# A change to a kernel

A Trainium2 kernel in Tile. Each change is traced through the code before it is run; then its result is given, and at the end why.

## The inputs

From the reference program:

~~~python
kernel_name = 'mk_recurrent_d1_jaxref_r4_dee1c3'
_drawn_inputs = setup_inputs
def setup_inputs(seed: int=0):
    np.random.seed(seed)
    _w = jnp.asarray
    def _L0_attn_setup():
        import jax, jax.numpy as jnp
        import numpy as np
        B, S, H = (4, 512, 512)
        key = jax.random.key(seed)
        k1, k2, k3 = jax.random.split(key, 3)
        xav_qkv = float(np.sqrt(6.0 / (H + 3 * H)))
        xav_out = float(np.sqrt(6.0 / (H + H)))
        return {'hidden_states': jax.random.normal(k1, (B, S, H), dtype=jnp.float32), 'w_qkv': jax.random.uniform(k2, (3 * H, H), minval=-xav_qkv, maxval=xav_qkv, dtype=jnp.float32), 'b_qkv': jnp.zeros((3 * H,), dtype=jnp.float32), 'w_out': jax.random.uniform(k3, (H, H), minval=-xav_out, maxval=xav_out, dtype=jnp.float32), 'b_out': jnp.zeros((H,), dtype=jnp.float32)}
    _L0_attn_in = _L0_attn_setup()
    def _L0_ffn_setup():
        import jax, jax.numpy as jnp
        import numpy as np
        TOP_K = 2
        EPS = 1e-06
        key = jax.random.key(seed)
        ks = jax.random.split(key, 5)
        B, S, D, E = (4, 512, 512, 8)
        sd = 1.0 / np.sqrt(D)
        return {'x': jax.random.normal(ks[0], (B, S, D), jnp.float32), 'router_w': jax.random.normal(ks[1], (D, E), jnp.float32) * sd, 'router_b': jnp.zeros((E,), jnp.float32), 'expert_w': jax.random.normal(ks[2], (E, D, D), jnp.float32) * sd, 'expert_b': jnp.zeros((E, D), jnp.float32), 'proj_w': jax.random.normal(ks[3], (D, D), jnp.float32) * sd, 'proj_b': jnp.zeros((D,), jnp.float32), 'norm_w': jnp.ones((D,), jnp.float32)}
    _L0_ffn_in = _L0_ffn_setup()
    _d = {'L0_attn_hidden_states': _L0_attn_in['hidden_states'], 'L0_attn_w_qkv': _L0_attn_in['w_qkv'], 'L0_attn_b_qkv': _L0_attn_in['b_qkv'], 'L0_attn_w_out': _L0_attn_in['w_out'], 'L0_attn_b_out': _L0_attn_in['b_out'], 'L0_ffn_router_w': _L0_ffn_in['router_w'], 'L0_ffn_router_b': _L0_ffn_in['router_b'], 'L0_ffn_expert_w': _L0_ffn_in['expert_w'], 'L0_ffn_expert_b': _L0_ffn_in['expert_b'], 'L0_ffn_proj_w': _L0_ffn_in['proj_w'], 'L0_ffn_proj_b': _L0_ffn_in['proj_b'], 'L0_ffn_norm_w': _L0_ffn_in['norm_w']}
    _x0 = _d['L0_attn_hidden_states']
    _d['L0_attn_hidden_states'] = jax.random.normal(jax.random.fold_in(jax.random.key(seed), 1), (2, 1024, 512), dtype=_x0.dtype)
    del _x0
    return _d
def setup_inputs(seed=0):
    import zlib
    import numpy as np
    out = dict(_drawn_inputs(seed))
    spreads = {'L0_attn_b_qkv': (0.0, 0.1),
     'L0_attn_b_out': (0.0, 0.1),
     'L0_ffn_router_b': (0.0, 0.446),
     'L0_ffn_expert_b': (0.0, 0.8),
     'L0_ffn_proj_b': (0.0, 0.387),
     'L0_ffn_norm_w': (1.0, 0.2)}
    factors = {}
    for name, (base, spread) in spreads.items():
        noise = np.random.default_rng([zlib.crc32(name.encode()), seed]).standard_normal(out[name].shape)
        drawn = base * np.exp(spread * noise) if base else spread * noise
        out[name] = jnp.asarray(drawn.astype(out[name].dtype))
    for name, factor in factors.items():
        out[name] = (out[name] * factor).astype(out[name].dtype)
    return out
~~~

## The kernel

This version passes the check below.

~~~python
import math
from contextlib import ExitStack
import concourse.bass as bass
import concourse.tile as tile
from concourse import mybir
from concourse.bass import ds, ts
from concourse.masks import make_identity
from concourse._compat import with_exitstack
FP = mybir.dt.float32
BF = mybir.dt.bfloat16
I32 = mybir.dt.int32
AF = mybir.ActivationFunctionType
ALU = mybir.AluOpType
AX = mybir.AxisListType
ENG = mybir.EngineType
PSUM = bass.MemoryType.PSUM
DRAM = bass.MemoryType.DRAM
P = 128
LN_EPS = 1e-5
RMS_EPS = 1e-6
LOWEST = -3.0e38
@with_exitstack
def kernel_body(
    ctx: ExitStack,
    tc: tile.TileContext,
    hidden: bass.AP,
    w_qkvT: bass.AP,
    b_qkv: bass.AP,
    w_outT: bass.AP,
    b_out: bass.AP,
    router_w: bass.AP,
    router_b: bass.AP,
    expert_w: bass.AP,
    expert_b: bass.AP,
    proj_w: bass.AP,
    proj_b: bass.AP,
    norm_w: bass.AP,
    out: bass.AP,
):
    nc = tc.nc
    B, S, H = hidden.shape
    E = router_w.shape[1]
    KC = H // P
    NTOK = B * S
    NT = NTOK // P
    ST = S // P
    G = 4
    SH = S // 512
    NS = 2 * NT + E - 1
    NSP = NS + 1
    scale = 1.0 / math.sqrt(H)
    x_d = hidden.rearrange("b (t p) h -> p (b t) h", p=P)
    out_d = out.rearrange("b (t p) h -> p (b t) h", p=P)
    const = ctx.enter_context(tc.tile_pool(name="const", bufs=1))
    keep = ctx.enter_context(tc.tile_pool(name="keep", bufs=1))
    dram = ctx.enter_context(tc.tile_pool(name="dram", bufs=1, space=DRAM))
    ps_mm = ctx.enter_context(tc.tile_pool(name="ps_mm", bufs=4, space=PSUM))
    def pool(name, bufs=1, side="left", **where):
        guard = tc.tile_pool(name=name, bufs=bufs, side=side, reuse_waits="tile", **where)
        return guard, guard.__enter__()
    ps_guard, ps_big = pool("ps_big", bufs=2, space=PSUM)
    def close(guard):
        guard.__exit__(None, None, None)
    free = set()
    def traced():
        return nc.cur_bb.bb.instructions
    def keep_order():
        last = {}
        for ins in traced():
            if ins.name in free:
                continue
            if ins.engine in last:
                tc.add_manual_dep(
                    ins,
                    last[ins.engine],
                    mybir.DependencyInfo(
                        mybir.DependencyClass.NoSync, mybir.DependencyReason.DATA
                    ),
                    reason="written order",
                )
            last[ins.engine] = ins.name
    pe, dve, act, gps, sp = nc.tensor, nc.vector, nc.scalar, nc.gpsimd, nc.sync
    QP = P // 4
    def put(d, rows):
        sp.dma_start(d.rearrange("q p f -> p q f"), rows.rearrange("p (q f) -> p q f", q=4))
    def take(z, d):
        sp.dma_start(z.rearrange("p i f -> p (i f)"), d.rearrange("q (a i) f -> (q a) (i f)", i=4))
    def turn(dst, z, order="(a i)"):
        dve.transpose(
            dst.rearrange(f"p j {order} -> p i j a", a=QP),
            z.rearrange("p i (j b) -> p i j b", b=QP),
        )
    def spread(eng, z, rows):
        for q in range(4):
            eng.dma_start(
                z[ts(q, QP)], rows[:, ts(q, P)].rearrange("(i a) f -> a i f", a=QP)
            )
    def turn_w(dst, z):
        for r in range(KC):
            dve.transpose(
                dst[:, :, ts(r, P)].rearrange("p j (i a) -> p i j a", a=QP),
                z[:, ts(r, 4), :].rearrange("p i (j b) -> p i j b", b=QP),
            )
    def in_turn(a):
        return a.rearrange("p (q j b) -> p j q b", q=4, b=QP)
    def own(a):
        return a.rearrange("p (j q b) -> p j q b", q=4, b=QP)
    xnT = [keep.tile([P, KC, S], FP, tag=f"xnT{b}", name=f"xnT{b}") for b in range(B)]
    vo = [keep.tile([P, ST, H], FP, tag=f"vo{b}", name=f"vo{b}") for b in range(B)]
    wqk = keep.tile([P, KC, H], FP, name="wqk")
    PW = 2 * P
    NPB = ST // 2
    qT = keep.tile([P, NPB, KC, PW], FP, name="qT")
    wqkT = qT.rearrange("p k c f -> p (k c f)").rearrange("p (n f) -> p n f", f=H)
    xn_d = dram.tile([NTOK, H], FP, name="xn_d")
    ho_d = dram.tile([NS * P, H], FP, name="ho_d")
    raw_guard, raw = pool("raw", side="right")
    ln_guard, ln = pool("ln")
    E1 = E + 1
    HH = H // 2
    rwvo = ln.tile([P, KC, H + E1], FP, name="rwvo")
    rw = rwvo[:, :, HH : HH + E1]
    halves = ((0, HH), (HH + E1, HH))
    x = {}
    def load_x(t):
        x[t] = ln.tile([P, H], FP, tag="x", name=f"x{t}", bufs=8)
        sp.dma_start(x[t], x_d[:, t, :])
    wv_in = raw.tile([P, KC, H], FP, name="wv_in")
    wZ = [raw.tile([P, H // QP, P], FP, tag=f"wZ{i}", name=f"wZ{i}") for i in range(2)]
    wo = raw.tile([P, KC, H], FP, name="wo")
    bqkv = const.tile([P, 3, KC], FP, name="bqkv")
    bqk = const.tile([P, 2, KC], FP, name="bqk")
    def load_wv(c):
        sp.dma_start(wv_in[:, c, :], w_qkvT[ts(c, P), ts(2, H)])
    def load_wo(n):
        sp.dma_start(
            wo[:, :, ts(n, HH)], w_outT[:, ts(n, HH)].rearrange("(c p) h -> p c h", p=P)
        )
    act.dma_start(bqkv, b_qkv.rearrange("p (i c) -> p i c", i=3))
    act.dma_start(rw[:, :, 0:E], router_w.rearrange("(c p) e -> p c e", p=P))
    load_wv(0)
    load_wo(0)
    for c in range(1, KC):
        load_wv(c)
    for t in range(2):
        load_x(t)
    load_wo(1)
    spread(sp, wZ[0], w_qkvT[:, ts(0, H)])
    for t in range(2, 8):
        load_x(t)
    ident = const.tile([P, P], FP, name="ident")
    make_identity(nc, ident)
    for q in range(4):
        for j in range(KC):
            gps.tensor_copy(bqk[ts(q, QP), :, j], bqkv[ts(j, QP), 0:2, q])
    ln_eps = const.tile([P, 1], FP, name="ln_eps")
    gps.memset(ln_eps, LN_EPS)
    rms_eps = const.tile([P, 1], FP, name="rms_eps")
    gps.memset(rms_eps, RMS_EPS)
    order = const.tile([P, E], FP, name="order")
    for e in range(E):
        gps.memset(order[:, e : e + 1], float(E - e))
    ones = const.tile([P, P], FP, name="ones")
    gps.memset(ones, 1.0)
    rb = const.tile([P, E1], FP, name="rb")
    gps.dma_start(rb[:, 0:E], router_b.partition_broadcast(P))
    bo = const.tile([P, H], FP, name="bo")
    mv = const.tile([P, NT, 2], FP, name="mv")
    std = const.tile([P, NT], FP, name="std")
    rstd = const.tile([P, NT], FP, name="rstd")
    shift = const.tile([P, NT], FP, name="shift")
    lg1 = const.tile([P, NT, E1], FP, name="lg1")
    lg = lg1[:, :, 0:E]
    ssq = const.tile([P, NT], FP, name="ssq")
    rms = const.tile([P, NT], FP, name="rms")
    rrms = const.tile([P, NT], FP, name="rrms")
    u = const.tile([P, KC], FP, name="u")
    csc = const.tile([P, NT], FP, name="csc")
    wp = const.tile([P, 2, 2, NT], FP, name="wp")
    wgt, pos = wp[:, 0], wp[:, 1]
    tok = const.tile([P, NSP], I32, name="tok")
    wgt_m = const.tile([P, 2, NT], FP, name="wgt_m")
    posi_m = const.tile([P, 2, NT], I32, name="posi_m")
    esl = const.tile([P, NSP], I32, name="esl")
    upper = const.tile([P, P], FP, name="upper")
    gps.memset(upper, 1.0)
    gps.affine_select(
        out=upper, in_=upper, pattern=[[1, P]], base=0, channel_multiplier=-1,
        compare_op=ALU.is_gt, fill=0.0,
    )
    iota = const.tile([P, P], FP, name="iota")
    gps.iota(
        iota, [[1, P]], base=0, channel_multiplier=0, allow_small_or_imprecise_dtypes=True
    )
    mixed = const.tile([P, QP, 4], FP, name="mixed")
    gps.iota(
        mixed, [[1, QP], [QP, 4]], base=0, channel_multiplier=0,
        allow_small_or_imprecise_dtypes=True,
    )
    number = const.tile([P, 1], FP, name="number")
    gps.iota(
        number, [[0, 1]], base=0, channel_multiplier=1, allow_small_or_imprecise_dtypes=True
    )
    mix = const.tile([P, P], FP, name="mix")
    gps.tensor_scalar(mix, mixed.rearrange("p a i -> p (a i)"), number, None, ALU.is_equal)
    tpart = const.tile([P, 2, NT, 2], FP, name="tpart")
    gps.iota(
        tpart[:, :, :, 0], [[0, 2], [1, NT]], base=0, channel_multiplier=0,
        allow_small_or_imprecise_dtypes=True,
    )
    gps.iota(
        tpart[:, :, :, 1], [[0, 2], [0, NT]], base=0, channel_multiplier=1,
        allow_small_or_imprecise_dtypes=True,
    )
    carry = const.tile([P, E, NT], FP, name="carry")
    gps.memset(carry, 1.0)
    gps.memset(carry[:, :, 0:1], 0.0)
    def weighted(w_, bias, name):
        s_ = raw.tile([P, H], FP, tag="s", name=name, bufs=3)
        for c in range(KC):
            b_ = bias[:, c : c + 1]
            if c:
                dve.scalar_tensor_tensor(s_, w_[:, c, :], b_, s_, ALU.mult, ALU.add)
            else:
                dve.tensor_scalar(s_, w_[:, c, :], b_, None, ALU.mult)
        return s_
    def columns(s_, name):
        ps = ps_mm.tile([P, 512], FP, tag="mm", name=name)
        for c in range(KC):
            pe.matmul(
                ps[:, c : c + 1], lhsT=s_[:, ts(c, P)], rhs=ones[:, 0:1], start=True, stop=True
            )
        return ps[:, 0:KC]
    DIRECT = 4
    def norm(g):
        gs = ts(g, 2)
        two = (2 * g, 2 * g + 1)
        for t in two:
            st = ln.tile([P, 6], FP, tag="bnst", name=f"bnst{t}", bufs=4)
            dve.bn_stats(st, x[t])
            dve.bn_aggr(mv[:, t, :], st)
        act.activation(
            std[:, gs], mv[:, gs, 1:2].rearrange("p t o -> p (t o)"), AF.Sqrt, bias=ln_eps
        )
        dve.reciprocal(rstd[:, gs], std[:, gs])
        dve.scalar_tensor_tensor(
            shift[:, gs], mv[:, gs, 0:1].rearrange("p t o -> p (t o)"), -1.0, rstd[:, gs],
            ALU.mult, ALU.mult,
        )
        for t in two:
            scaled = dict(bias=shift[:, t : t + 1], scale=rstd[:, t : t + 1])
            if t < DIRECT:
                xw[t] = raw.tile([P, H], FP, tag="xw", name=f"xw{t}", bufs=DIRECT)
                act.activation(xw[t], x[t], AF.Identity, **scaled)
            xn_[t] = ln.tile([P, H], FP, tag="xn", name=f"xn{t}", bufs=5)
            act.activation(in_turn(xn_[t]), own(x[t]), AF.Identity, **scaled)
        if two[0] >= DIRECT:
            for t in two:
                xs[t] = dram.tile([4, P, P], FP, tag="xn_s", name=f"xn_s{t}", bufs=6)
                put(xs[t], xn_[t])
        for t in two:
            if t + 8 < NT:
                load_x(t + 8)
        for t in two:
            sp.dma_start(xn_d[ts(t, P), :], xn_[t])
        if two[0] >= DIRECT:
            for t in two:
                xz[t] = ln.tile([P, 4, P], FP, tag="xz", name=f"xz{t}", bufs=6)
                take(xz[t], xs.pop(t))
    xs, xz, xn_, xw = {}, {}, {}, {}
    def turn_x(t):
        dst = xnT[t // ST][:, :, ts(t % ST, P)]
        if t >= DIRECT:
            turn(dst, xz.pop(t))
            return
        ps = ps_mm.tile([P, 512], FP, tag="mm", name=f"xt{t}").rearrange(
            "p (j f) -> p j f", j=KC
        )
        for j in range(KC):
            pe.transpose(ps[:, j, :], xw[t][:, ts(j, P)], ident)
        dve.tensor_copy(dst, ps)
    wvT = {}
    def turn_wv(c):
        ps = ps_mm.tile([P, 512], FP, tag="mm", name=f"wvt{c}").rearrange(
            "p (o f) -> p o f", o=KC
        )
        for oc in range(KC):
            pe.transpose(ps[:, oc, :], wv_in[:, c, ts(oc, P)], ident)
        wvT[c] = raw.tile([P, KC, P], FP, name=f"wvT{c}")
        dve.tensor_copy(wvT[c], ps)
    def product_vo(n, hc):
        at_, size = halves[n]
        ps = ps_mm.tile([P, 512], FP, tag="mm", name=f"pvo{hc}_{n}")
        for c in range(KC):
            pe.matmul(
                ps[:, :size],
                lhsT=wvT[hc][:, c, :],
                rhs=wo[:, c, ts(n, HH)],
                start=(c == 0),
                stop=(c == KC - 1),
            )
        act.copy(rwvo[:, hc, at_ : at_ + size], ps[:, :size])
    turn_wv(0)
    turn_wv(1)
    for hc in range(KC):
        product_vo(0, hc)
        if hc + 2 < KC:
            turn_wv(hc + 2)
        if hc == 2:
            norm(0)
    turn_w(wqkT[:, 0:KC], wZ[0])
    product_vo(1, 0)
    norm(1)
    bb = raw.tile([P, KC], FP, name="bb")
    dve.tensor_tensor(bb, bqkv[:, 0, :], bqkv[:, 1, :], ALU.mult)
    product_vo(1, 1)
    sq_ = weighted(wqkT[:, 0:KC], bqk[:, 1], "sq")
    product_vo(1, 2)
    norm(2)
    product_vo(1, 3)
    pbb = ps_mm.tile([P, 512], FP, tag="mm", name="pbb")
    pe.matmul(pbb[:, 0:KC], lhsT=ones, rhs=bb, start=True, stop=True)
    dve.tensor_reduce(rb[:, E:E1], pbb[:, 0:KC], AX.X, ALU.add)
    turn_x(0)
    turn_x(1)
    dve.tensor_copy(rw[:, :, E], columns(sq_, "pw"))
    for t in range(NT):
        if t % 2 == 0 and t + 6 < NT:
            norm(t // 2 + 3)
        if t + 2 < NT:
            turn_x(t + 2)
        pv = ps_big.tile([P, 2, 512], FP, tag="big", name=f"pv{t}")
        for n, cols in enumerate((ds(0, HH + E1), ds(HH + E1, HH))):
            for c in range(KC):
                pe.matmul(
                    pv[:, n, : HH + E1 * (1 - n)],
                    lhsT=xnT[t // ST][:, c, ts(t % ST, P)],
                    rhs=rwvo[:, c, cols],
                    start=(c == 0),
                    stop=(c == KC - 1),
                )
        dst = vo[t // ST][:, t % ST, :].rearrange("p (n f) -> p n f", n=2)
        act.copy(dst, pv[:, :, 0:HH])
        dve.tensor_tensor(lg1[:, t, :], pv[:, 0, HH : HH + E1], rb, ALU.add)
        if t == 1:
            spread(sp, wZ[1], w_qkvT[:, ts(1, H)])
        if t == 2:
            gps.dma_start(bo, b_out.partition_broadcast(P))
        if t == 4:
            turn_w(wqkT[:, KC:], wZ[1])
        if t == 6:
            sk_ = weighted(wqkT[:, KC:], bqk[:, 0], "sk")
        if t == 8:
            vb = weighted(wo, bqkv[:, 2], "vb")
        if t == 9:
            dve.tensor_copy(u, columns(sk_, "pu"))
        if t == 11:
            pvb = ps_mm.tile([P, 512], FP, tag="mm", name="pvb")
            pe.matmul(pvb, lhsT=ones, rhs=vb, start=True, stop=True)
            dve.tensor_tensor(bo, pvb, bo, ALU.add)
            close(raw_guard)
            ew_guard, ewp = pool("ew", side="right")
            ew = ewp.tile([P, E, KC, H], FP, name="ew")
        if t == 12:
            for e in range(E):
                sp.dma_start(ew[:, e], expert_w[e].rearrange("(c p) f -> p c f", p=P))
    close(ln_guard)
    eb_guard, ebp = pool("eb", side="right")
    eb = ebp.tile([P, E, H], FP, name="eb")
    sp.dma_start(eb, expert_b.partition_broadcast(P))
    def queries(oc):
        ps = ps_big.tile([P, SH, 512], FP, tag="big", name=f"pq{oc}")
        for half in range(SH):
            for c in range(KC):
                pe.matmul(
                    ps[:, half, :],
                    lhsT=wqk[:, c, ts(oc, P)],
                    rhs=xnT[0][:, c, ts(half, 512)],
                    start=(c == 0),
                    stop=(c == KC - 1),
                )
        act.activation(
            qT[:, :, oc, :],
            ps.rearrange("p a (k f) -> p (a k) f", f=PW),
            AF.Identity,
            bias=u[:, oc : oc + 1],
        )
    def queries_of(k, bank):
        for oc in range(KC):
            ps = bank(f"pr{k}_{oc}")
            for c in range(KC):
                pe.matmul(
                    ps[:, :PW],
                    lhsT=wqk[:, c, ts(oc, P)],
                    rhs=xnT[1][:, c, ts(k, PW)],
                    start=(c == 0),
                    stop=(c == KC - 1),
                )
            act.activation(qT[:, k, oc, :], ps[:, :PW], AF.Identity, bias=u[:, oc : oc + 1])
    def product(hc):
        ps = ps_mm.tile([P, 512], FP, tag="mm", name=f"pqk{hc}")
        for c in range(KC):
            pe.matmul(
                ps,
                lhsT=wqkT[:, c, ts(hc, P)],
                rhs=wqkT[:, KC + c, :],
                start=(c == 0),
                stop=(c == KC - 1),
            )
        act.copy(wqk[:, hc, :], ps)
    rt_guard, rt = pool("rt")
    def bc(a):
        return a.unsqueeze(2).to_broadcast([P, NT, E])
    hot = rt.tile([P, 2, NT, E], FP, name="hot")
    def first_max(src, n):
        m = rt.tile([P, NT], FP, name=f"m{n}")
        dve.tensor_reduce(m, src, AX.X, ALU.max)
        key = rt.tile([P, NT, E], FP, name=f"key{n}")
        dve.tensor_tensor(key, src, bc(m), ALU.is_equal)
        dve.tensor_tensor(
            key, key, order.unsqueeze(1).to_broadcast([P, NT, E]), ALU.mult
        )
        km = rt.tile([P, NT], FP, name=f"km{n}")
        dve.tensor_reduce(km, key, AX.X, ALU.max)
        dve.tensor_tensor(hot[:, n], key, bc(km), ALU.is_equal)
        return m
    m1 = first_max(lg, 0)
    rest = rt.tile([P, NT, E], FP, name="rest")
    dve.scalar_tensor_tensor(rest, hot[:, 0], LOWEST, lg, ALU.mult, ALU.add)
    m2 = first_max(rest, 1)
    ex = rt.tile([P, NT], FP, name="ex")
    dve.tensor_tensor(ex, m2, m1, ALU.subtract)
    act.activation(ex, ex, AF.Exp)
    both = rt.tile([P, E, NT], FP, name="both")
    dve.tensor_tensor(both.rearrange("p e t -> p t e"), hot[:, 0], hot[:, 1], ALU.add)
    upto = rt.tile([P, E, NT], FP, name="upto")
    def flat(a):
        return a.rearrange("p a b -> p (a b)")
    dve.tensor_tensor_scan(flat(upto), flat(carry), flat(both), 0.0, ALU.mult, ALU.add)
    before = rt.tile([P, E, NT], FP, name="before")
    dve.tensor_tensor(before, upto, both, ALU.subtract)
    product(0)
    product(1)
    pk = ps_mm.tile([P, 512], FP, tag="mm", name="pk")
    pe.matmul(pk[:, 0:E], lhsT=ones, rhs=upto[:, :, NT - 1], start=True, stop=True)
    pr_ = ps_mm.tile([P, 512], FP, tag="mm", name="prank")
    pe.matmul(pr_[:, : E * NT], lhsT=upper, rhs=flat(both), start=True, stop=False)
    pe.matmul(pr_[:, : E * NT], lhsT=ones, rhs=flat(before), start=False, stop=True)
    cnt = rt.tile([P, E], I32, name="cnt")
    dve.tensor_scalar(cnt, pk[:, 0:E], float(P - 1), None, ALU.add)
    dve.tensor_scalar(cnt, cnt, 7, None, ALU.logical_shift_right)
    nsl = rt.tile([P, E], FP, name="nsl")
    dve.tensor_copy(nsl, cnt)
    end = rt.tile([P, E], FP, name="end")
    dve.tensor_tensor_scan(end, ones[:, 0:E], nsl, 0.0, ALU.mult, ALU.add)
    first = rt.tile([P, E], FP, name="first")
    dve.tensor_tensor(first, end, nsl, ALU.subtract)
    dve.tensor_scalar(first, first, float(P), None, ALU.mult)
    row = rt.tile([P, E, NT], FP, name="row")
    dve.tensor_tensor(
        row,
        pr_[:, : E * NT].rearrange("p (e t) -> p e t", e=E),
        first.unsqueeze(2).to_broadcast([P, E, NT]),
        ALU.add,
    )
    for n in range(2):
        dve.tensor_tensor(
            hot[:, n], hot[:, n], row.rearrange("p e t -> p t e"), ALU.mult
        )
    dve.tensor_reduce(pos, hot, AX.X, ALU.add)
    loi = rt.tile([P, 2, NT], I32, name="loi")
    dve.tensor_copy(loi, pos)
    dve.tensor_scalar(loi, loi, P - 1, None, ALU.bitwise_and)
    lo = rt.tile([P, 2, NT], FP, name="lo")
    dve.tensor_copy(lo, loi)
    hi = rt.tile([P, 2, NT], FP, name="hi")
    dve.tensor_tensor(hi, pos, lo, ALU.subtract)
    dve.tensor_scalar(hi, hi, 1.0 / P, None, ALU.mult)
    tsel = rt.tile([P, 2 * NT, 2, NSP], BF, name="tsel")
    hsel = rt.tile([P, 2 * NT, NSP], BF, name="hsel")
    dve.tensor_tensor(
        hsel,
        iota[:, 0:NSP].unsqueeze(1).to_broadcast([P, 2 * NT, NSP]),
        flat(hi).unsqueeze(2).to_broadcast([P, 2 * NT, NSP]),
        ALU.is_equal,
    )
    tp = tpart.rearrange("p n t k -> p (n t) k")
    for k in range(2):
        dve.tensor_tensor(
            tsel[:, :, k, :],
            hsel,
            tp[:, :, k].unsqueeze(2).to_broadcast([P, 2 * NT, NSP]),
            ALU.mult,
        )
    product(2)
    product(3)
    queries(0)
    pt_ = ps_mm.tile([P, 512], FP, tag="mm", name="ptok")
    LG = 8
    for g in range(2 * NT // LG):
        lsel = rt.tile([P, LG, P], BF, tag="lsel", name=f"lsel{g}", bufs=4)
        dve.tensor_tensor(
            lsel,
            mixed.rearrange("p a i -> p (a i)").unsqueeze(1).to_broadcast([P, LG, P]),
            flat(lo)[:, ts(g, LG)].unsqueeze(2).to_broadcast([P, LG, P]),
            ALU.is_equal,
        )
        for j in range(LG):
            i = g * LG + j
            pe.matmul(
                pt_[:, : 2 * NSP],
                lhsT=lsel[:, j, :],
                rhs=tsel[:, i].rearrange("p k s -> p (k s)"),
                start=(i == 0),
                stop=(i == 2 * NT - 1),
            )
    tk = rt.tile([P, 2, NSP], FP, name="tk")
    dve.tensor_copy(tk.rearrange("p k s -> p (k s)"), pt_[:, : 2 * NSP])
    dve.scalar_tensor_tensor(
        tok, tk[:, 0, :], float(P), tk[:, 1, :], ALU.mult, ALU.add
    )
    past = rt.tile([P, NSP, E], FP, name="past")
    dve.tensor_tensor(
        past,
        iota[:, 0:NSP].unsqueeze(2).to_broadcast([P, NSP, E]),
        end.unsqueeze(1).to_broadcast([P, NSP, E]),
        ALU.is_ge,
    )
    npast = rt.tile([P, NSP], FP, name="npast")
    dve.tensor_reduce(npast, past, AX.X, ALU.add)
    dve.tensor_scalar(esl, npast, float(E - 1), None, ALU.min)
    den2 = rt.tile([P, NT], FP, name="den2")
    dve.tensor_scalar(den2, ex, 1.0, None, ALU.add)
    dve.reciprocal(wgt[:, 0], den2)
    dve.tensor_tensor(wgt[:, 1], ex, wgt[:, 0], ALU.mult)
    dve.tensor_scalar(csc, lg1[:, :, E], scale, None, ALU.mult)
    close(rt_guard)
    queries(1)
    pm = ps_mm.tile([P, 512], FP, tag="mm", name="pm")
    pe.matmul(
        pm[:, : 4 * NT], lhsT=mix, rhs=wp.rearrange("p k n t -> p (k n t)"), start=True, stop=True
    )
    pm_ = pm[:, : 4 * NT].rearrange("p (k n t) -> p k n t", k=2, n=2)
    dve.tensor_copy(wgt_m, pm_[:, 0])
    dve.tensor_copy(posi_m, pm_[:, 1])
    for oc in range(2, KC):
        queries(oc)
    pw_guard, pwp = pool("pw")
    pw = pwp.tile([P, KC, H], FP, name="pw")
    mo_guard, mo = pool("mo", bufs=3)
    LR = 8
    regs, xg, xs, sz, gT = {}, {}, {}, {}, {}
    def expert_of(s):
        if s % LR == 0:
            n = min(LR, NS - s)
            was = len(traced())
            _, got = nc.values_load_multi_w_load_instructions(
                esl[0:1, s : s + n],
                engines=(ENG.PE, ENG.DVE),
                min_val=0,
                max_val=E - 1,
                skip_runtime_bounds_check_because="a count of comparisons, held below E",
            )
            regs.update({s + i: r for i, r in enumerate(got)})
            free.update(ins.name for ins in traced()[was:])
        return regs.pop(s)
    def gather(s):
        xg[s] = mo.tile([P, H], FP, tag="xg", name=f"xg{s}")
        gps.indirect_dma_start(
            out=xg[s],
            out_offset=None,
            in_=xn_d,
            in_offset=bass.IndirectOffsetOnAxis(ap=tok[:, s : s + 1], axis=0),
        )
    def put_s(s):
        xs[s] = dram.tile([4, P, P], FP, tag="xs", name=f"xs{s}", bufs=4)
        put(xs[s], xg.pop(s))
    def take_s(s):
        sz[s] = mo.tile([P, 4, P], FP, tag="sz", name=f"sz{s}")
        take(sz[s], xs.pop(s))
    def turn_s(s):
        gT[s] = mo.tile([P, KC, P], FP, tag="gT", name=f"gT{s}", bufs=2)
        turn(gT[s], sz.pop(s), "(i a)")
    def expert(s):
        r = expert_of(s)
        ph = ps_mm.tile([P, 512], FP, tag="mm", name=f"ph{s}")
        g_ = gT.pop(s)
        for c in range(KC):
            pe.matmul(
                ph,
                lhsT=g_[:, c, :],
                rhs=ew[:, ds(r, 1), c, :].rearrange("p e f -> p (e f)"),
                start=(c == 0),
                stop=(c == KC - 1),
            )
        h = mo.tile([P, H], FP, tag="h", name=f"h{s}")
        dve.tensor_tensor(
            h, ph, eb[:, ds(r, 1), :].rearrange("p e f -> p (e f)"), ALU.add
        )
        act.activation(h, h, AF.Silu)
        act.dma_start(ho_d[ts(s, P), :], h)
    steps = ((gather, 4), (put_s, 3), (take_s, 2), (turn_s, 1), (expert, 0))
    def pipeline(steps, i, n):
        for step, lead in steps:
            if 0 <= i + lead < n:
                step(i + lead)
    for s in range(-steps[0][1], NS):
        pipeline(steps, s, NS)
        if s == LR:
            for q in range(4):
                sp.dma_start(
                    pw[ts(q, QP)], proj_w[ts(q, P), :].rearrange("(j b) f -> b j f", b=QP)
                )
    close(mo_guard)
    close(eb_guard)
    close(ew_guard)
    KH = KC // 2
    NP = NT // 2
    at_guard, at = pool("at", bufs=2)
    cm_guard, cm = pool("cm", bufs=2)
    pb = cm.tile([P, H], FP, name="pb", bufs=1)
    nw = cm.tile([P, H], FP, name="nw", bufs=1)
    hg, cs, cz, ct, xr, y = {}, {}, {}, {}, {}, {}
    ps_, pz, pT, den, rden, base = {}, {}, {}, {}, {}, {}
    sw, tw = {}, {}
    def left(k):
        a_ = qT[:, k % NPB]
        return [a_[:, ds(h * KH, KH), ts(i, P)] for i in range(2) for h in range(2)]
    def right(b):
        return [xnT[b][:, ds(h * KH, KH), ts(n, 512)] for h in range(2) for n in range(2)]
    def sum_left(k):
        a11, a12, a21, a22 = left(k)
        w_ = at.tile([P, 3, KH, P], FP, tag="sw", name=f"sw{k}")
        s2, s3, s4 = (w_[:, i] for i in range(3))
        gps.tensor_tensor(s3, a11, a21, ALU.subtract)
        gps.tensor_tensor(a21, a21, a22, ALU.add)
        gps.tensor_tensor(s2, a21, a11, ALU.subtract)
        gps.tensor_tensor(s4, a12, s2, ALU.subtract)
        sw[k] = a21, s2, s3, s4
    def sum_right(b):
        b11, b12, b21, b22 = right(b)
        w_ = at.tile([P, 3, KH, 512], FP, tag="tw", name=f"tw{b}", bufs=1)
        t2, t3, t4 = (w_[:, i] for i in range(3))
        dve.tensor_tensor(t3, b22, b12, ALU.subtract)
        dve.tensor_tensor(b12, b12, b11, ALU.subtract)
        dve.tensor_tensor(t2, b22, b12, ALU.subtract)
        dve.tensor_tensor(t4, b21, t2, ALU.subtract)
        tw[b] = b12, t2, t3, t4
    def fetch(t):
        hg[t] = []
        for n in range(2):
            g_ = cm.tile([P, H], FP, tag=f"hg{n}", name=f"hg{n}_{t}")
            gps.indirect_dma_start(
                out=g_,
                out_offset=None,
                in_=ho_d,
                in_offset=bass.IndirectOffsetOnAxis(ap=posi_m[:, n, t : t + 1], axis=0),
            )
            hg[t].append(g_)
    def combine(t):
        a_, b_ = hg.pop(t)
        act.activation(a_, a_, AF.Copy, scale=wgt_m[:, 0, t : t + 1])
        cb = cm.tile([P, H], FP, tag="cb", name=f"cb{t}")
        dve.scalar_tensor_tensor(cb, b_, wgt_m[:, 1, t : t + 1], a_, ALU.mult, ALU.add)
        cs[t] = dram.tile([4, P, P], FP, tag="cs", name=f"cs{t}", bufs=4)
        put(cs[t], cb)
    def take_c(t):
        cz[t] = cm.tile([P, 4, P], FP, tag="cz", name=f"cz{t}")
        take(cz[t], cs.pop(t))
    def fetch_x(t):
        xr[t] = cm.tile([P, H], FP, tag="xr", name=f"xr{t}")
        sp.dma_start(xr[t], xn_d[ts(t, P), :])
    def turn_c(t):
        ct[t] = cm.tile([P, KC, P], FP, tag="ct", name=f"ct{t}")
        turn(ct[t], cz.pop(t), "(i a)")
    def add_b(t):
        gps.tensor_tensor(in_turn(xr[t]), in_turn(xr[t]), own(pb), ALU.add)
    def project(t):
        po = ps_mm.tile([P, 512], FP, tag="mm", name=f"po{t}")
        c_ = ct.pop(t)
        for c in range(KC):
            pe.matmul(
                po, lhsT=c_[:, c, :], rhs=pw[:, c, :], start=(c == 0), stop=(c == KC - 1)
            )
        y[t] = cm.tile([P, H], FP, tag="y", name=f"y{t}", bufs=4)
        dve.tensor_tensor(own(y[t]), own(po), in_turn(xr.pop(t)), ALU.add)
        act.activation(po, y[t], AF.Square, accum_out=ssq[:, t : t + 1])
    def gates(ts_):
        g_ = ds(ts_[0], len(ts_))
        act.activation(rms[:, g_], ssq[:, g_], AF.Sqrt, bias=rms_eps, scale=1.0 / H)
        dve.reciprocal(rrms[:, g_], rms[:, g_])
        for t in ts_:
            base[t] = cm.tile([P, H], FP, tag="base", name=f"base{t}", bufs=4)
            sp.dma_start(base[t], x_d[:, t, :])
            dve.scalar_tensor_tensor(y[t], y[t], rrms[:, t : t + 1], nw, ALU.mult, ALU.mult)
            act.activation(y[t], y[t], AF.Silu)
            bg = cm.tile([P, H], FP, tag="bg", name=f"bg{t}", bufs=1)
            gps.tensor_tensor(bg, bo, y[t], ALU.mult)
            gps.tensor_tensor(base[t], base[t], bg, ALU.add)
    def softmax(t, sc):
        nm = at.tile([P, 1], FP, tag="nm", name=f"nm{t}")
        dve.tensor_reduce(nm, sc, AX.X, ALU.max)
        ct_ = csc[:, t : t + 1]
        dve.tensor_scalar(nm, nm, -scale, ct_, ALU.mult, ALU.subtract)
        dve.tensor_tensor(nm, nm, ct_, ALU.add)
        pr = at.tile([P, S], FP, tag="pr", name=f"pr{t}")
        den[t] = at.tile([P, 1], FP, tag="den", name=f"den{t}", bufs=4)
        act.activation(in_turn(pr), own(sc), AF.Exp, bias=nm, scale=scale, accum_out=den[t])
        ps_[t] = dram.tile([4, P, 2 * P], FP, tag="ps", name=f"ps{t}", bufs=4)
        put(ps_[t], pr)
    def inverse(t):
        rden[t] = at.tile([P, 1], FP, tag="rden", name=f"rden{t}", bufs=4)
        dve.reciprocal(rden[t], den.pop(t))
    def scores(t):
        sc = ps_big.tile([P, SH, 512], FP, tag="big", name=f"sc{t}")
        for half in range(SH):
            for c in range(KC):
                pe.matmul(
                    sc[:, half, :],
                    lhsT=qT[:, t // 2 % NPB, c, ts(t % 2, P)],
                    rhs=xnT[t // ST][:, c, ts(half, 512)],
                    start=(c == 0),
                    stop=(c == KC - 1),
                )
        softmax(t, sc.rearrange("p a f -> p (a f)"))
    def pair_scores(k):
        a11, a12, a21, a22 = left(k)
        b11, b12, b21, b22 = right(k // NPB)
        (s1, s2, s3, s4), (t1, t2, t3, t4) = sw.pop(k), tw[k // NPB]
        sc = at.tile([P, 2, 2, 512], FP, tag="sc", name=f"sc{k}", bufs=1)
        c11, c12, c21, c22 = (sc[:, i, n] for i in range(2) for n in range(2))
        def times(l_, r_):
            ps = ps_s.tile([P, 512], FP, tag="s", name=f"pp{k}")
            for c in range(KH):
                pe.matmul(
                    ps, lhsT=l_[:, c, :], rhs=r_[:, c, :], start=(c == 0), stop=(c == KH - 1)
                )
            return ps
        def plus(dst, ps, other):
            dve.tensor_tensor(dst, ps, other, ALU.add)
        act.copy(c11, times(a11, b11))
        yield
        plus(c12, times(s2, t2), c11)
        yield
        plus(c21, times(s3, t3), c12)
        yield
        p5 = times(s1, t1)
        plus(c22, p5, c21)
        plus(c12, p5, c12)
        yield
        plus(c21, times(a22, t4), c21)
        yield
        p3 = times(s4, b22)
        softmax(2 * k + 1, sc[:, 1].rearrange("p n f -> p (n f)"))
        plus(c12, p3, c12)
        yield
        plus(c11, times(a12, b21), c11)
        softmax(2 * k, sc[:, 0].rearrange("p n f -> p (n f)"))
        yield
    def take_p(t):
        pz[t] = at.tile([P, 4, 2 * P], FP, tag="pz", name=f"pz{t}")
        take(pz[t], ps_.pop(t))
    def turn_p(t):
        pT[t] = at.tile([P, ST, P], FP, tag="pT", name=f"pT{t}")
        turn(pT[t], pz.pop(t))
    def attend(t, widths):
        b, qt = divmod(t, ST)
        p_, g_, x_, r_ = pT.pop(t), y.pop(t), base.pop(t), rden.pop(t)
        o = at.tile([P, H], FP, tag="o", name=f"o{t}")
        at_ = 0
        for w_ in widths:
            cols = ds(at_, w_)
            po = ps_mm.tile([P, 512], FP, tag="mm", name=f"so{t}_{at_}")
            for kt in range(ST):
                pe.matmul(
                    po[:, :w_],
                    lhsT=p_[:, kt, :],
                    rhs=vo[b][:, kt, cols],
                    start=(kt == 0),
                    stop=(kt == ST - 1),
                )
            o_ = o[:, cols]
            dve.scalar_tensor_tensor(o_, po[:, :w_], r_, g_[:, cols], ALU.mult, ALU.mult)
            dve.tensor_tensor(o_, o_, x_[:, cols], ALU.add)
            sp.dma_start(out_d[:, t, cols], o_)
            at_ += w_
    def both_of(step, k):
        if k < NP:
            for t in (2 * k, 2 * k + 1):
                step(t)
    both_of(fetch, 0)
    sum_left(1)
    scores(0)
    both_of(combine, 0)
    both_of(fetch, 1)
    take_p(0)
    scores(1)
    close(ps_guard)
    ps_guard, ps_s = pool("ps_s", bufs=4, space=PSUM)
    both_of(take_c, 0)
    both_of(fetch_x, 0)
    sp.dma_start(pb, proj_b.partition_broadcast(P))
    take_p(1)
    sp.dma_start(nw, norm_w.partition_broadcast(P))
    sum_right(0)
    both_of(inverse, 0)
    queries_of(0, lambda name: ps_mm.tile([P, 512], FP, tag="mm", name=name))
    for k in range(NP):
        more = k + 1 < NP
        if more:
            n = pair_scores(k + 1)
            if k:
                both_of(turn_c, k + 1)
                both_of(add_b, k + 1)
                if k + 2 < NP:
                    sum_left(k + 2)
            next(n)
            next(n)
            if k == 0:
                both_of(combine, 1)
                both_of(take_c, 1)
            next(n)
            turn_p(2 * k)
            next(n)
            if k == 0:
                both_of(turn_c, 0)
                both_of(add_b, 0)
            next(n)
            turn_p(2 * k + 1)
            next(n)
            next(n)
            if k == 0:
                both_of(turn_c, 1)
                sum_left(2)
                both_of(fetch, 2)
            if k + 1 < NPB:
                queries_of(k + 1, lambda name: ps_s.tile([P, 512], FP, tag="s", name=name))
            both_of(combine, k + 2)
            if k == 0:
                both_of(project, 0)
                both_of(fetch_x, 1)
                both_of(add_b, 1)
            both_of(project, k + 1)
            both_of(fetch, k + 3)
            both_of(inverse, k + 1)
            both_of(take_p, k + 1)
            gates(range(0, 4) if k == 0 else (2 * k + 2, 2 * k + 3))
            both_of(take_c, k + 2)
            both_of(fetch_x, k + 2)
            if k + 2 == NPB:
                sum_right(1)
        else:
            turn_p(2 * k + 1)
        attend(2 * k, (H,))
        if k + 2 == NP:
            turn_p(2 * k + 2)
        attend(2 * k + 1, (H,) if more else (HH, P, P))
    for guard in (cm_guard, at_guard, pw_guard, ps_guard):
        close(guard)
    keep_order()
_INS = [
    "L0_attn_hidden_states",
    "L0_attn_w_qkv",
    "L0_attn_b_qkv",
    "L0_attn_w_out",
    "L0_attn_b_out",
    "L0_ffn_router_w",
    "L0_ffn_router_b",
    "L0_ffn_expert_w",
    "L0_ffn_expert_b",
    "L0_ffn_proj_w",
    "L0_ffn_proj_b",
    "L0_ffn_norm_w",
]
def kernel(**inputs):
    import numpy as _np
    import concourse.bacc as _bacc
    import concourse.tile as _tile
    from concourse import mybir as _mybir
    from concourse.bass_utils import run_bass_kernel_spmd as _run
    laid = {n: _np.asarray(inputs[n]) for n in _INS}
    laid["L0_attn_w_qkv"] = laid["L0_attn_w_qkv"].T
    laid["L0_attn_w_out"] = laid["L0_attn_w_out"].T
    laid["L0_attn_b_qkv"] = laid["L0_attn_b_qkv"].reshape(-1, 128).T
    nc = _bacc.Bacc("TRN2", target_bir_lowering=False, num_devices=1)
    arrays, args = {}, []
    for name in _INS:
        a = _np.ascontiguousarray(laid[name])
        arrays[f"in_{name}_dram"] = a
        args.append(
            nc.dram_tensor(
                f"in_{name}_dram", a.shape, _mybir.dt.from_np(a.dtype), kind="ExternalInput"
            ).ap()
        )
    shape = inputs["L0_attn_hidden_states"].shape
    args.append(
        nc.dram_tensor(
            "out_0_dram", shape, _mybir.dt.from_np(_np.dtype("float32")), kind="ExternalOutput"
        ).ap()
    )
    with _tile.TileContext(nc) as tc:
        kernel_body(tc, *args)
    r = _run(nc, [arrays], core_ids=[0])
    return r.results[0]["out_0_dram"]
~~~

## The check

Each version is built for the chip and then run in the instruction-level simulator with its race detector on. The run must end, and the outputs must be finite and agree with the reference within bounds. A version can fail by a data race, a semaphore race, a deadlock, NaN or inf, wrong values, a read of memory that it has not written, or a refusal by the build. The simulator fills memory that was never written with NaN and refuses most reads of bytes that still belong to an earlier tile. Tile gives a tile its slot at its first write; tiles of one tag take their slots in the order in which the code first writes them, while other ready work may be reordered; a deadlock over slots is found when the kernel is built. The race detector takes semaphore waits and drains, with what follows from them, as order. Queue order serves between TensorE's matmuls and transposes, except in the row-tile case below; on another engine it does not order a compute instruction's write after an earlier compute instruction's read, whatever the distance. It also counts as data races, when nothing orders them, two engines on one PSUM bank and 32-partition quadrant, reads included; two matmuls from different row tiles of one tiling mode into one bank and quadrant; and two Pool instructions in which different Q7 cores both read or both write the same 16 partitions, the cores being counted from each operand's start partition. A wait on an engine's compute instruction covers its earlier compute instructions. Most reads of SBUF or PSUM bytes last written under another tensor's name are refused, padding included.

## Change 1, to the kernel above

~~~diff
--- before.py
+++ after.py
@@ -585,7 +585,8 @@
         r = expert_of(s)
         ph = ps_mm.tile([P, 512], FP, tag="mm", name=f"ph{s}")
         g_ = gT.pop(s)
-        for c in range(KC):
+        def mm():
+          for c in range(KC):
             pe.matmul(
                 ph,
                 lhsT=g_[:, c, :],
@@ -593,6 +594,11 @@
                 start=(c == 0),
                 stop=(c == KC - 1),
             )
+        if s >= 2 * NT:
+            with tc.If(r < 5):
+                mm()
+        else:
+            mm()
         h = mo.tile([P, H], FP, tag="h", name=f"h{s}")
         dve.tensor_tensor(
             h, ph, eb[:, ds(r, 1), :].rearrange("p e f -> p (e f)"), ALU.add
~~~

### Trace

1. The diff has two hunks, both in `expert(s)`. Hunk one wraps the four-step c loop in a local function `mm()`. Hunk two calls `mm()` under `with tc.If(r < 5)` when `s >= 2 * NT`, and plainly otherwise. They touch PSUM tile `ph{s}` (tag "mm", pool `ps_mm`, bufs=4), its reader on VectorE, the loaded value `r`, `gT[s]`, `ew`, and the instruction list that `keep_order` walks. No shape or pool size changes.

2. Sizes. hidden is (2, 1024, 512), so NTOK = 2048, NT = 16, E = 8, and NS = 2*16 + 8 - 1 = 39. The plain branch covers s = 0..31. The guarded branch covers s = 32..38, seven slots.

3. Hunk one, first trip s = 0. `g_ = gT.pop(s)` is bound before `mm()`, and `r` and `ph` are closed over and called at once. The body issues c = 0..3 with start at c = 0 and stop at c = 3. The indented `for` is legal Python. A middle trip, s = 15, is identical. So the wrapping alone gives the same instructions.

4. Hunk two: what is `r` for s = 32..38? `expert_of(32)` has 32 % 8 == 0, n = min(8, 7) = 7, and loads `esl[0:1, 32:39]`. `esl` is `min(npast, E - 1)`, where `npast` counts experts whose `end` is <= s. Each `end` is a running sum of ceil(count/128).

5. Does some slot s >= 32 have r >= 5? r < 5 at slot s needs end[4] > s. At s = 38, end[4] >= 39 would need experts 0..4 to fill 39 tiles. Total rows are 2 * 2048 = 4096, so five experts can reach at most 32 full tiles plus a partial excess below 5, which is 36. Hence at s = 36, 37 and 38 the value is at least 5 whatever the data are. With router biases of spread 0.446 and logits of about unit spread, experts 5..7 hold many tiles, so s = 32 onward most likely already reads 6 or 7. The condition is false on those trips.

6. What is skipped, and what still runs? The four matmuls are the only writers of `ph{s}`. After the If stands, unguarded, `dve.tensor_tensor(h, ph, eb[:, ds(r, 1), :]..., ALU.add)`. There is no Else and no memset. At s = 38 this reads all [128, 512] fp32 of a bank no instruction has written under the name `ph38`.

7. What bytes are in the bank? `ps_mm` has four slots and in this stretch only `ph` uses tag "mm", so ph36 follows ph32, and ph32 follows ph28. The bank holds an earlier tile's sums, such as those of ph28 for slot 32. The check refuses most reads of bytes that still belong to an earlier tile. The PSUM page of the Trainium skill says data stay in a bank until something writes them, so on silicon it would be finite stale sums; in this check it is a refused read.

8. Would the values matter anyway? Slots 32 up to end[7] - 1 hold real tokens of the last experts. `ho_d` rows there would be gathered by `fetch` through `posi_m`, so values would be wrong too. That comes later than the read in step 6.

9. Registers: is the condition available to the engines involved? `r` is loaded with `engines=(ENG.PE, ENG.DVE)`. The If body holds only PE matmuls, and PE has the value. Whether `tc.If` also needs it on ACT, Pool and SP is not visible in the printed lines; the Trainium skill does not say. This leaves a possible refusal at build, not a shown one.

10. Order list: `keep_order` walks `nc.cur_bb.bb.instructions` once at the end. If the If opens a new block, only later instructions get the written order edges. Those edges are NoSync, so losing them takes away no wait that the data needs; it could change the schedule. The builder's handling is not printed, so no deadlock is established. The `free` slice in `expert_of` is taken before the If opens, so it names the same loads.

11. Matmul waits inside the skipped block: any release of `gT` and `ph` slots depends on accessors within the If. Tile generates those semaphores and treats the block as a unit, so a hang is not shown.

12. Weighing. Certain from the printed lines is the read of unwritten `ph` at slots 36..38, and very likely from slot 32. Possible but unshown are a build refusal over the condition's engines and a scheduling deadlock. Wrong values follow only if the read is tolerated. The forecast is that the run will stop at the VectorE add over `ph` holding an earlier tile's bytes.

Verdict before the run: it reads memory that it has not written, or goes out of bounds (chance of passing: 3 in 100).

### Result

The version read memory that it had not written, or went out of bounds.

~~~text
RuntimeError: Attempt to read data for psum tensor ph32_1668 (id: 81) accessed memory that's potentially conflicting with
  - ph28_1576 (line 586, id: 77)
~~~

## Trying a fix

Steps 6 and 7 found it: ph32 had no writer, so the VectorE add met ph28's bytes (ids 81 and 77). `tc.If(r < 5)` also drops the real slots of step 8. A repair needs a test for padding and a writer of `ph` on both paths.

~~~diff
--- before.py
+++ after.py
@@ -530,4 +530,7 @@
     dve.tensor_reduce(npast, past, AX.X, ALU.add)
     dve.tensor_scalar(esl, npast, float(E - 1), None, ALU.min)
+    dve.tensor_scalar(
+        esl[:, NS:NSP], end[:, E - 1 : E], -1.0, float(NS), ALU.mult, ALU.add
+    )
     den2 = rt.tile([P, NT], FP, name="den2")
     dve.tensor_scalar(den2, ex, 1.0, None, ALU.add)
@@ -553,5 +556,5 @@
     def expert_of(s):
         if s % LR == 0:
-            n = min(LR, NS - s)
+            n = min(LR, NSP - s)
             was = len(traced())
             _, got = nc.values_load_multi_w_load_instructions(
@@ -596,5 +599,6 @@
             )
         if s >= 2 * NT:
-            with tc.If(r < 5):
+            dve.memset(ph, 0.0)
+            with tc.If(regs[NS] < NS - s):
                 mm()
         else:
~~~

The spare column 39 of `esl` now holds 39 - end[7], between 0 and 7, and arrives with the last load of eight. Slot s runs its matmuls exactly when s < end[7]; a padding slot reads zeros, and no position points to its rows. No tile is added. The risk left is the If itself: written-order edges may be lost for instructions before it, and later code has not yet run behind it. A pass is more likely than not. Chance of passing: 70 in 100.

The patched version passed the check.

By the code, `dve.memset(ph, 0.0)` writes all of `ph` before the If, whichever path is taken; the pass shows that no unwritten read was met and that the outputs hold with the new condition. No chip ran it. The patch cures the fault. It gives up an overlap: in slots 32..38 the matmuls wait for the memset even when they run. The result does not show which slots skipped, nor any hunk alone. The text "a count of comparisons, held below E" should be mended, since the load now also carries 39 - end[7].

## Why change 1 failed

The deciding rule is the check's: most reads of bytes that still belong to an earlier tile are refused, and the VectorE add's read of `ph` is one of them. Before the change every slot ran its four matmuls, and the first with `start=True` wrote all 512 columns of `ph` before the add.

A chip would be harmed (not run). The PSUM page of the Trainium skill says data stay until written, so the add would take stale sums. Slot 32 holds real tokens unless all eight counts are multiples of 128, and `fetch` gathers those rows of `ho_d`.

The trace in hindsight. Steps 5 to 7 decided it and hold. The bound in step 5 recounts: (4096 + 5*127)/128 gives at most 36 tiles for five experts, so slots 36..38 skip whatever the data are. Step 5's estimate that slot 32 already skips is confirmed by the message.

Step 9's doubt about a build refusal is settled: the failing version reached a run. Steps 10 and 11 rested on builder behaviour that is not printed; the failing version met no deadlock at build, and the patched version ran to the end. Step 8's second fault, live slots of experts 5..7 skipped, is gone from the patched version: `39 - end[7] < 39 - s` holds exactly when s < end[7].

To carry over. When a PSUM tile's only writers move under a runtime condition while its reader stays outside, check that the other branch leaves every byte read written, and that the condition is false only for slots whose result nobody uses; a clamped index cannot tell an empty slot from the last expert's.
